# A change to a kernel

A Trainium2 kernel in raw Bass. Each change is traced through the code before it is run; then its result is given, and at the end why.

## The inputs

The reference program's inputs, by name, type and shape:

~~~text
L0_attn_x: float32 [2, 1024, 256]
L0_attn_wq: float32 [256, 256]
L0_attn_wk: float32 [256, 256]
L0_attn_wv: float32 [256, 256]
L0_attn_wo: float32 [256, 256]
L0_attn_fq1_w: float32 [16, 16]
L0_attn_fq1_b: float32 [16]
L0_attn_fq2_w: float32 [16, 16]
L0_attn_fq2_b: float32 [16]
L0_attn_fk1_w: float32 [16, 16]
L0_attn_fk1_b: float32 [16]
L0_attn_fk2_w: float32 [16, 16]
L0_attn_fk2_b: float32 [16]
L0_attn_norm_w: float32 [16]
L0_ffn_ln1_w: float32 [256]
L0_ffn_wq: float32 [256, 2048]
L0_ffn_wk: float32 [256, 512]
L0_ffn_wv: float32 [256, 512]
L0_ffn_wo: float32 [2048, 256]
L0_ffn_ln2_w: float32 [256]
L0_ffn_gate_w: float32 [256, 8]
L0_ffn_w1: float32 [8, 256, 1024]
L0_ffn_w2: float32 [8, 1024, 256]
L0_ffn_w3: float32 [8, 256, 1024]
~~~

## The kernel

This version passes the check below. Parts that the changes do not touch are left out, as marked.

~~~python
from contextlib import ExitStack
import concourse.bass as bass
from concourse import mybir
F32 = mybir.dt.float32
F32R = mybir.dt.float32r
BF16 = mybir.dt.bfloat16
U32 = mybir.dt.uint32
ALU = mybir.AluOpType
ACT = mybir.ActivationFunctionType
AX = mybir.AxisListType
P = 128
D = 256
KB = D // P
BATCH, SEQ = 2, 1024
NT = BATCH * SEQ // P
TB = SEQ // P
DK = 16
HB = P // DK
NH, NKV, DH = 32, 8, 64
G = NH // NKV
E, F = 8, 1024
FB = F // P
TOPK = 2
NS = TOPK * NT + E - 1
UR = 3
assert NS % UR == 0
RUN = NS // UR
HALF = SEQ // 2
# ... lines 29 to 35 stand in the diff
STEP_ITEM = ["H0", "H1", "H2", "V2", "F0", "F1", "F2", "V1"]
def item_of(t):
    n, ct = divmod(t, TB)
    kind, i = STEP_ITEM[ct]
# ... lines 40 to 58 left out
def build(nc, a, out):
    ctx = ExitStack()
    with ctx:
        def sb(name, shape, dt=F32):
            return ctx.enter_context(nc.sbuf_tensor(name, shape, dt))
        def wait_alone(engine, sem, value):
            value = engine.to_reg(value)
            engine.wait_ge(S("constants_ready"), NCONST)
            engine.wait_ge(sem, value)
        def turned_bank(t, k):
            return wide[:, 2 * t + k, :] if t < 2 else bank[2 * (t - 2) + k][:]
        def score_bank(t, h):
            if t % TB < TB // 2:
                return wide[:, h, :]
# ... lines 73 to 78 stand in the diff
        def S(name):
            if name not in sems:
                sems[name] = ctx.enter_context(nc.semaphore(name))
            return sems[name]
        bank = [ctx.enter_context(nc.psum_tensor(f"bank{i}", [P, 512], F32)) for i in range(4)]
        wide = ctx.enter_context(nc.psum_tensor("wide", [P, 4, 512], F32))
        x_all = sb("x_all", [P, NT, D])
        acc = sb("acc", [P, NT, D])
        rT_all = sb("rT_all", [P, KB, NT * P])
        wo2 = sb("wo2", [P, NKV, 2, D])
# ... lines 89 to 94 stand in the diff
        def part(at, n, pattern, **dims):
            return arena[:, at:at + n].rearrange(pattern, **dims)
        w_size = KB * F
        w1_e = [part((3 * u) * w_size, w_size, "p (k f) -> p k f", k=KB) for u in range(UR)]
        w3_e = [part((3 * u + 1) * w_size, w_size, "p (k f) -> p k f", k=KB) for u in range(UR)]
        w2_e = [part((3 * u + 2) * w_size, w_size, "p (f d) -> p f d", f=FB) for u in range(UR)]
        wnat = part(0, 4 * KB * D, "p (w k d) -> p w k d", w=4, k=KB)
        small = sb("small", [DK, 4 * DK + 5])
        rep = sb("rep", [DK, HB, DK])
        bd = sb("bd", [P, HB, DK])
        fdiagT = sb("fdiagT", [P, 4, HB, DK])
        wfeat = part(4 * KB * D, 4 * KB * D, "p (w k d) -> p w k d", w=4, k=KB)
        wvT = part(8 * KB * D, KB * D, "p (k d) -> p k d", k=KB)
        woT = part(9 * KB * D, KB * D, "p (k d) -> p k d", k=KB)
        smallr = sb("smallr", [P, 5])
        fbias = smallr[:, 0:4]
        normw = smallr[:, 4:5]
        fbias_q = sb("fbias_q", [P, 1])
        ln1 = sb("ln1", [P, KB])
        ln2 = sb("ln2", [P, KB])
# ... lines 115 to 122 stand in the diff
        def pair_tile(i):
            n = KB * BATCH * P
            return spare[:, i * n:(i + 1) * n].rearrange("p (k b c) -> p k b c", k=KB, b=BATCH)
        at = 14336
        def stage1(i):
            n = KB * BATCH * P
            return arena[:, at + i * n:at + (i + 1) * n]
        xn = stage1(0).rearrange("p (b d) -> p b d", b=BATCH)
        xnT = stage1(1).rearrange("p (k b c) -> p k b c", k=KB, b=BATCH)
        q1s = pair_tile(0)
        k1s = pair_tile(1)
        qT = pair_tile(2)
        kT = pair_tile(3)
        ktok = pair_tile(4)
        kvt = pair_tile(7)
        state = stage1(2).rearrange("p (k b c) -> p k b c", k=KB, b=BATCH)
        osq = pair_tile(5)
# ... lines 140 to 149 stand in the diff
        junk = stage1(7).rearrange("p (b d) -> p b d", b=BATCH)
        wq_g = sb("wq_g", [P, 2, KB, G * DH])
        wkv_g = sb("wkv_g", [P, 2, KB, 2 * DH])
        khi = sb("khi", [P, 3 * HALF], F32R)
# ... lines 154 to 157 left out
        probs = [part(i * G * SEQ, G * SEQ, "p (h m) -> p h m", h=G) for i in range(2)]
# ... lines 159 to 161 left out
        pT = [[part(2 * G * SEQ + (i * TB + m) * G * P, G * P, "p (o c) -> p (o c)", o=1) for m in range(TB)] for i in range(2)]
# ... lines 163 to 178 left out
        hrstd = sb("hrstd", [P, NT])
        hmean = sb("hmean", [P, NT, 2])
# ... lines 181 to 215 left out
        zeros = sb("zeros", [P, D])
# ... lines 217 to 222 left out
        xs = nc.dram_tensor("xs", (NS * P, D), F32, kind="Internal").ap()
# ... lines 224 to 278 left out
        def _(gp):
            nc.gpsimd.memset(ident[:], 0.0).then_inc(S("constants_ready"), 1)
            nc.gpsimd.memset(tri[:], 1.0).then_inc(S("constants_ready"), 1)
            nc.gpsimd.memset(headmask[:], 1.0).then_inc(S("constants_ready"), 1)
            nc.gpsimd.memset(eps[:], EPS).then_inc(S("constants_ready"), 1)
            nc.gpsimd.memset(neghalf[:], -0.5).then_inc(S("constants_ready"), 1)
            nc.gpsimd.iota(experts[:], [[1, E]], base=0, channel_multiplier=0,
                           allow_small_or_imprecise_dtypes=True).then_inc(S("constants_ready"), 1)
            nc.gpsimd.iota(hundreds[:], [[P, NT]], base=0, channel_multiplier=0,
                           allow_small_or_imprecise_dtypes=True).then_inc(S("constants_ready"), 1)
            nc.gpsimd.iota(slotno[:], [[1, NS]], base=0, channel_multiplier=0,
                           allow_small_or_imprecise_dtypes=True).then_inc(S("constants_ready"), 1)
            nc.gpsimd.memset(ones[:], 1.0).then_inc(S("constants_ready"), 1)
            nc.gpsimd.memset(zeros[:], 0.0).then_inc(S("constants_ready"), 1)
            nc.gpsimd.memset(restart[:], 1.0).then_inc(S("constants_ready"), 1)
            nc.gpsimd.memset(change[:], 0.0).then_inc(S("constants_ready"), 1)
            nc.gpsimd.memset(starts[:], 0.0).then_inc(S("constants_ready"), 1)
            gp.wait_ge(S("constants_ready"), 13)
            nc.gpsimd.affine_select(out=ident[:], in_=ident[:], compare_op=ALU.not_equal, fill=1.0, base=0,
                                    pattern=[[-1, P]], channel_multiplier=1).then_inc(S("constants_ready"), 1)
            nc.gpsimd.affine_select(out=tri[:], in_=tri[:], compare_op=ALU.is_ge, fill=0.0, base=0,
                                    pattern=[[1, P]], channel_multiplier=-1).then_inc(S("constants_ready"), 1)
            nc.gpsimd.affine_select(out=headmask[:], in_=headmask[:], compare_op=ALU.is_ge, fill=0.0, base=0,
                                    pattern=[[-DK, HB]], channel_multiplier=1).then_inc(S("constants_ready"), 1)
            nc.gpsimd.memset(restart[:, :, 0:1], 0.0).then_inc(S("constants_ready"), 1)
            nc.gpsimd.memset(starts[:, 0:NS:RUN], 1.0).then_inc(S("constants_ready"), 1)
            gp.wait_ge(S("constants_ready"), 18)
            nc.gpsimd.affine_select(out=headmask[:], in_=headmask[:], compare_op=ALU.is_ge, fill=0.0, base=DK - 1,
                                    pattern=[[DK, HB]], channel_multiplier=-1).then_inc(S("constants_ready"), 1)
# ... lines 308 to 315 stand in the diff
            def x_power(part):
                gp.wait_ge(S("ve_x"), part + 1)
# ... lines 318 to 340 stand in the diff
                cols = slice(place_in_half(n, half), place_in_half(n, half) + HALF)
                gp.wait_ge(S("khi_ready"), i + 1)
                if i:
                    gp.wait_ge(S("k_doubled"), i)
                nc.gpsimd.tensor_copy(khi[DH:P, cols], khi[0:DH, cols]).then_inc(S("khi_doubled"), 1)
                gp.wait_ge(S("khi_doubled"), i + 1)
                gp.wait_ge(S("klo_ready"), i + 1)
                nc.gpsimd.tensor_copy(klo[DH:P, cols], klo[0:DH, cols]).then_inc(S("k_doubled"), 1)
            gp.wait_ge(S("rT_ready"), TB)
            nc.gpsimd.memset(causal, 0.0).then_inc(S("causal_cleared"), 1)
            gp.wait_ge(S("causal_cleared"), 1)
            nc.gpsimd.affine_select(out=causal[:, SEQ - P:SEQ], in_=causal[:, SEQ - P:SEQ], compare_op=ALU.is_ge, fill=MASKED, base=0,
                                    pattern=[[-1, P]], channel_multiplier=1).then_inc(S("causal_ready"), 1)
            gp.wait_ge(S("causal_ready"), 1)
            double(0, 0)
            doubled = 1
            for t in range(TILES + 1):
                item = item_of(t - 1) if t else None
                if item and item[1] == 0:
                    if t > 1:
                        gp.wait_ge(S("rinv_spread"), t - 1)
                    double(item[0], item[2])
                    doubled += 1
                if t:
                    gp.wait_ge(S("k_doubled"), doubled)
                    gp.wait_ge(S("rinv_ready"), t)
                    nc.gpsimd.tensor_copy(spread[(t - 1) % 2].rearrange("p x (u d) -> p x u d", u=2),
                                          rinv[:, (t - 1) % 2].rearrange("p (u x o) -> p x u o", x=2, o=1).to_broadcast([P, 2, 2, DH])).then_inc(S("rinv_spread"), 1)
            gp.wait_ge(S("k_doubled"), 2 * NSEQ)
            power(0, NT, hrstd[:], hve[:], "ve_h", "rstd_h")
            gp.wait_ge(S("t_ready"), 1)
            gp.wait_ge(S("rows_known"), 1)
            gp.wait_ge(S("xs_zeroed"), 16)
# ... lines 374 to 378 left out
            with gp.Fori(0, NS // UR) as it:
                for u in range(UR):
                    gp.wait_ge(S(f"y_ready{u}"), it + 1)
                    gp.dma_start(ys_v[:, bass.ds(it + u * RUN, 1)].rearrange("p o d -> p (o d)"), y_sb[u][:]).then_inc(S(f"ys_stored{u}"), 16)
            for u in range(UR):
                gp.wait_ge(S(f"ys_stored{u}"), 16 * (NS // UR))
            for t in range(NT):
                for k in range(TOPK):
                    nc.gpsimd.indirect_dma_start(out=yg[:, t, k], out_offset=None, in_=ys,
                                                 in_offset=bass.IndirectOffsetOnAxis(ap=rowi[:, k, t:t + 1], axis=0)).then_inc(S(f"gathered{t // 4}"), 16)
        @block.scalar
        def _(act):
            act.dma_start(x_all[:], a["L0_attn_x"].rearrange("b (t p) d -> p (b t) d", p=P)).then_inc(S("x_loaded"), 16)
            act.wait_ge(S("small_psum"), 1)
            nc.scalar.copy(smallr[:], bank[3][:, 4 * DK:4 * DK + 5]).then_inc(S("smallr_ready"), 1)
            act.wait_ge(S("smallr_ready"), 1)
            nc.scalar.activation(fbias_q[:], smallr[:, 0:1], ACT.Copy, scale=DK ** -0.5).then_inc(S("fbias_q_ready"), 1)
            act.wait_ge(S("fbias_q_ready"), 1)
            act.wait_ge(S("wT_psum"), 1)
            nc.scalar.copy(wvT, bank[2][:].rearrange("p (k d) -> p k d", k=KB)).then_inc(S("wT_ready"), 1)
            act.wait_ge(S("wT_psum"), 2)
            nc.scalar.activation(woT, bank[3][:].rearrange("p (k d) -> p k d", k=KB), ACT.Copy, scale=normw).then_inc(S("wT_ready"), 1)
            for n in range(4):
                act.wait_ge(S("wfeat_psum"), n + 1)
# ... lines 403 to 475 stand in the diff
                    return
                at = place_in_half(n, half)
                src = bank_of(item)
                act.wait_ge(S("projected"), n * 6 + half * 3 + i + 1)
                if i == 0:
                    nc.scalar.copy(khi[0:DH, at:at + HALF], src[0:DH]).then_inc(S("khi_ready"), 1)
                    nc.scalar.copy(vT[:, half * HALF:(half + 1) * HALF], src[DH:P]).then_inc(S("vT_ready"), 1)
                else:
                    for u in range(2):
                        ins = nc.scalar.activation(qhl[0:DH, 2 * (i - 1) + u, at:at + HALF], src[u * DH:(u + 1) * DH], ACT.Copy, scale=DH ** -0.5)
                    ins.then_inc(S("qhi_ready"), 1)
            def exponent(t, h):
                w = (t % TB + 1) * P
                act.wait_ge(S("nmax_ready"), G * t + h + 1)
                nc.scalar.activation(probs[t % 2][:, h, 0:w], probs[t % 2][:, h, 0:w], ACT.Exp, bias=nmax[:, t % 2, h:h + 1], scale=-1.0,
                                     accum_out=rsum[:, t % 2, h:h + 1]).then_inc(S("exp_done"), 1)
            def evacuate_part(t, p):
                for m in third(t, p):
                    j = blocks_before(t) + m
                    if j % 2 == 0:
                        act.wait_ge(S("pT_psum"), j + 1)
                        nc.scalar.copy(*turned_to(t, m)).then_inc(S("pT_even"), 1)
# ... lines 498 to 537 left out
            with act.Fori(0, NS // UR) as it:
                for u in range(UR):
# ... lines 540 to 547 left out
                    nc.scalar.copy(y_sb[u][:], bank[u][:, 0:D]).then_inc(S(f"y_ready{u}"), 1)
            for quarter in range(4):
                cols = slice(quarter * (NT // 4), (quarter + 1) * (NT // 4))
                act.wait_ge(S("mean_f"), quarter + 1)
                nc.scalar.activation(hve[:, cols], hmean[:, cols, 1], ACT.Sqrt, bias=eps[:, 0:1]).then_inc(S("std_f"), 1)
        @block.vector
        def _(v):
            v.wait_ge(S("constants_ready"), NCONST)
            v.wait_ge(S("small_psum"), 1)
            v.wait_ge(S("smallr_ready"), 1)
            for n in range(4):
                ins = nc.vector.tensor_tensor(fdiagT[:, n], bank[3][:, n * DK:(n + 1) * DK].rearrange("p (o e) -> p o e", o=1).to_broadcast([P, HB, DK]),
                                              headmask[:].rearrange("p (h o) -> p h o", o=1).to_broadcast([P, HB, DK]), ALU.mult)
            ins.then_inc(S("fdiag_ready"), 1)
            v.wait_ge(S("ln_loaded"), 16 * (2 * KB + 1))
            for k in range(KB):
                ins = nc.vector.tensor_scalar(gate[:, k], gate[:, k], ln2[:, k:k + 1], None, ALU.mult)
            ins.then_inc(S("gate_ready"), 1)
            v.wait_ge(S("x_loaded"), 16)
            def x_statistics(part):
                tiles = [i for i in range(NT) if (i % TB > 0) == part]
                for i in tiles:
                    ins = nc.vector.bn_stats(stf[:, i], x_all[:, i])
                ins.then_inc(S("ve_x_st"), 1)
                v.wait_ge(S("ve_x_st"), part + 1)
                for i in tiles:
                    ins = nc.vector.bn_aggr(hmean[:, i], stf[:, i])
# ... lines 575 to 674 stand in the diff
                src = bank_of(item)
                at = 0 if i == "V" else place_in_half(n, half)
                if i == "V":
                    v.wait_ge(S("v2_psum"), 2 * n + half + 1)
                    nc.vector.tensor_copy(vt[:, n % 2, half * TB // 2:(half + 1) * TB // 2], src[:, 0:TB // 2 * DH].rearrange("p (t d) -> p t d", d=DH)).then_inc(S("v2_ready"), 1)
                elif i == 0:
                    v.wait_ge(S("khi_ready"), n * 2 + half + 1)
                    v.wait_ge(S("vT_ready"), n * 2 + half + 1)
                    nc.vector.tensor_tensor(klo[0:DH, at:at + HALF], src[0:DH], khi[0:DH, at:at + HALF].bitcast(F32), ALU.subtract).then_inc(S("klo_ready"), 1)
                else:
                    v.wait_ge(S("qhi_ready"), n * 4 + half * 2 + i)
                    for u in range(2):
                        h = 2 * (i - 1) + u
                        ins = nc.vector.scalar_tensor_tensor(out=qhl[DH:P, h, at:at + HALF], in0=src[u * DH:(u + 1) * DH], scalar=DH ** -0.5,
                                                             in1=qhl[0:DH, h, at:at + HALF].bitcast(F32), op0=ALU.mult, op1=ALU.subtract)
                    ins.then_inc(S("qlo_ready"), 1)
            def maximum(t, h):
                w = (t % TB + 1) * P
                v.wait_ge(S("scores2"), G * t + h + 1)
                nc.vector.tensor_tensor_reduce(out=probs[t % 2][:, h, 0:w], in0=score_bank(t, h)[:, 0:w], in1=causal[:, SEQ - w:SEQ], scale=-1.0, scalar=-MASKED,
                                               op0=ALU.add, op1=ALU.min, accum_out=nmax[:, t % 2, h:h + 1]).then_inc(S("nmax_ready"), 1)
# ... lines 696 to 703 left out
            for t in range(TILES + 2):
# ... lines 705 to 725 left out
                if weighing:
                    n, ct = divmod(t - 2, TB)
                    v.wait_ge(S("proj2"), t - 1)
                    at = acc[:, n % BATCH * TB + ct]
# ... lines 730 to 810 left out
            for quarter in range(4):
# ... lines 812 to 827 left out
                nc.vector.reciprocal(hrstd[:, tiles[0]:tiles[-1] + 1], hve[:, tiles[0]:tiles[-1] + 1]).then_inc(S("rstd_f"), 1)
                v.wait_ge(S("rstd_f"), quarter + 1)
                for i in tiles:
                    nc.vector.tensor_scalar(acc[:, i], acc[:, i], hmean[:, i, 0:1], hrstd[:, i:i + 1], ALU.subtract, ALU.mult).then_inc(S("fn_ready"), 1)
                for i in tiles:
                    v.wait_ge(S("fn_ready"), i + 1)
                    nc.vector.tensor_tensor(x_all[:, i], x_all[:, i], acc[:, i], ALU.add).then_inc(S("out_ready"), 1)
        @block.tensor
        def _(pe):
            mm = nc.tensor.matmul
            pe.wait_ge(S("constants_ready"), NCONST)
            pe.wait_ge(S("small_loaded"), 16 * 9)
            mm(bank[3][:, 0:4 * DK + 5], rep[:].rearrange("p h e -> p (h e)"), small[:], start=True, stop=True).then_inc(S("small_psum"), 1)
# ... lines 841 to 848 left out
            for n in range(4):
                for k in range(KB):
                    for f in range(KB):
                        ins = mm(wide[:, n, (k * KB + f) * P:(k * KB + f + 1) * P], wnat[:, n // 2, f, k * P:(k + 1) * P],
                                 fdiagT[:, n].rearrange("p h e -> p (h e)"), start=True, stop=True)
# ... lines 854 to 860 stand in the diff
                            ins = nc.tensor.transpose(to[:, (k * BATCH + b) * P:(k * BATCH + b + 1) * P], src(k, b), ident[:])
                    ins.then_inc(S(given), 1)
                def feature(to, n, given):
                    for f in range(KB):
                        for k in range(KB):
# ... lines 866 to 878 stand in the diff
                        for m in range(3):
                            for j in range(4):
                                dst = bank[2][j * 32:(j + 1) * 32, (k * BATCH + b) * P:(k * BATCH + b + 1) * P]
# ... lines 882 to 924 stand in the diff
                    for b in range(BATCH):
                        for k in range(KB):
# ... lines 927 to 963 stand in the diff
                if i == "V":
                    pe.wait_ge(S("v2_ready"), 2 * n + half + 1)
                elif i == 0:
# ... lines 967 to 976 left out
            def project(item):
# ... lines 978 to 991 left out
                for k in range(KB):
                    w = wkv_g[:, g % 2, k] if i == 0 else wq_g[:, g % 2, k, (i - 1) * P:i * P]
                    at = b * SEQ + half * HALF
# ... lines 995 to 1005 left out
            def score(t, h):
                n, ct = divmod(t, TB)
                if ct == 0 and h == 0:
                    pe.wait_ge(S("k_doubled"), n * 2 + 1)
                    pe.wait_ge(S("qlo_ready"), n * 4 + 1)
                if ct == 0 and h == 2:
                    pe.wait_ge(S("qlo_ready"), n * 4 + 2)
                if ct == TB // 2 and h == 0:
                    pe.wait_ge(S("k_doubled"), n * 2 + 2)
                    pe.wait_ge(S("qlo_ready"), n * 4 + 4)
                if t:
                    pe.wait_ge(S("nmax_ready"), scores_read(t, h))
                w = (ct + 1) * P
                at = place_in_half(n, ct >= TB // 2) + ct % (TB // 2) * P
                q = qhl[:, h, at:at + P]
                for half in range(1 if w <= HALF else 2):
                    lo, cols = place_in_half(n, half), min(w - half * HALF, HALF)
                    dst = score_bank(t, h)[:, half * HALF:half * HALF + cols]
                    mm(dst, q, khi[:, lo:lo + cols], start=True, stop=False)
                    ins = mm(dst, q, klo[:, lo:lo + cols], start=False, stop=True)
                ins.then_inc(S("scores2"), 1)
# ... lines 1027 to 1146 left out
~~~

## The check

Each version is built for the chip and then run in the instruction-level simulator with its race detector on. The run must end, and the outputs must be finite and agree with the reference within bounds. A version can fail by a data race, a semaphore race, a deadlock, NaN or inf, wrong values, a read of memory that it has not written, or a refusal by the build. The simulator fills memory that was never written with NaN and refuses most reads of bytes that still belong to an earlier tile. The race detector takes semaphore waits and drains, with what follows from them, as order. Queue order serves between TensorE's matmuls and transposes, except in the row-tile case below; on another engine it does not order a compute instruction's write after an earlier compute instruction's read, whatever the distance. It also counts as data races, when nothing orders them, two engines on one PSUM bank and 32-partition quadrant, reads included; two matmuls from different row tiles of one tiling mode into one bank and quadrant; and two Pool instructions in which different Q7 cores both read or both write the same 16 partitions, the cores being counted from each operand's start partition. A wait on an engine's compute instruction covers its earlier compute instructions. Most reads of SBUF or PSUM bytes last written under another tensor's name are refused, padding included.

## Change 1, to the kernel above

~~~diff
--- before.py
+++ after.py
@@ -29,7 +29,9 @@
 PAIRS = TB * (TB + 1) // 2
 EPS = 1e-5
 MASKED = -1e30
-NCONST = 23
+NCONST = 25
+ROWS = 4
+HR = HB // ROWS
 ROUTED = 13
 NSEQ = NKV * BATCH
 TILES = NSEQ * TB
@@ -73,6 +75,8 @@
             return wide[:, 2 * (h % 2):2 * (h % 2) + 2, :].rearrange("p a b -> p (a b)")
         def x_pairs(x, s):
             return x[:].rearrange("p (b t) d -> p b t d", b=BATCH)[:, :, bass.ds(s, 1)].rearrange("p b o d -> p b (o d)")
+        def x_pairs_of(x, s):
+            return x[:].rearrange("p (b t) -> p b t", b=BATCH)[:, :, s:s + 1]
         def x_part(x, part):
             return x[:].rearrange("p (b t) -> p b t", b=BATCH)[:, :, 1:TB] if part else x[:].rearrange("p (b t) -> p b t", b=BATCH)[:, :, 0:1]
         sems = {}
@@ -89,6 +93,8 @@
         ident = sb("ident", [P, P])
         tri = sb("tri", [P, P])
         headmask = sb("headmask", [P, HB])
+        rowmask = sb("rowmask", [P, HR])
+        rowpairs = sb("rowpairs", [P, 2 * HR])
         experts = sb("experts", [P, E])
         neghalf = sb("neghalf", [P, 1])
         arena = sb("arena", [P, UR * 3 * KB * F])
@@ -115,8 +121,9 @@
         gate = sb("gate", [P, KB, E])
         at = 10 * KB * D
         n = KB * BATCH * HB * P
-        qx = part(at, n, "p (k b h c) -> p k b h c", k=KB, b=BATCH, h=HB)
-        sm = part(at + n, n, "p (k b h c) -> p k b h c", k=KB, b=BATCH, h=HB)
+        qx = part(at, n // ROWS, "p (k b h c) -> p k b h c", k=KB, b=BATCH, h=HR)
+        aos = part(at + n // ROWS, BATCH * D, "p (b d) -> p b d", b=BATCH)
+        sm = part(at + n, n, "p (k j b h c) -> p k j b h c", k=KB, j=ROWS, b=BATCH, h=HR)
         vp = part(at + 2 * n, BATCH * 2 * D, "p (b j c e) -> p b j c e", b=BATCH, c=4, e=DK)
         vpad = part(at + 2 * n, BATCH * 2 * D, "p (b k j r e) -> p b k j r e", b=BATCH, k=KB, r=2, e=2 * DK)
         spare = wo2[:].rearrange("p g j d -> p (g j d)")
@@ -140,10 +147,13 @@
         orstd = stage1(3)
         oms = stage1(4)
         onT = pair_tile(6)
+        xnmr = sb("xnmr", [P, NT])
         st6 = sb("st6", [P, BATCH, 6])
         mv = sb("mv", [P, BATCH, 2])
-        ve = sb("ve", [P, BATCH])
-        rstd = sb("rstd", [P, BATCH])
+        ve = sb("ve", [P, 3, BATCH])
+        rstd = sb("rstd", [P, 3, BATCH])
+        ves = {name: ve[:, i] for i, name in enumerate(("ao", "x1", "y"))}
+        rstds = {name: rstd[:, i] for i, name in enumerate(("ao", "x1", "y"))}
         aon = stage1(5).rearrange("p (b d) -> p b d", b=BATCH)
         rn = stage1(6).rearrange("p (b d) -> p b d", b=BATCH)
         ysum = sb("ysum", [P, BATCH])
@@ -308,8 +318,11 @@
             nc.gpsimd.tensor_copy(rep[:], ident[0:DK, 0:DK].rearrange("p (o e) -> p o e", o=1).to_broadcast([DK, HB, DK])).then_inc(S("constants_ready"), 1)
             nc.gpsimd.memset(vp[:], 0.0).then_inc(S("constants_ready"), 1)
             nc.gpsimd.memset(state[:], 0.0).then_inc(S("constants_ready"), 1)
+            gp.wait_ge(S("constants_ready"), NCONST - 3)
+            nc.gpsimd.tensor_scalar(bd[:], headmask[:].rearrange("p (h o) -> p h o", o=1).to_broadcast([P, HB, DK]), 1.0 / DK, None, ALU.mult).then_inc(S("constants_ready"), 1)
+            nc.gpsimd.tensor_tensor(rowpairs[:], headmask[:, 0:2 * HR], headmask[:, 2 * HR:4 * HR], ALU.add).then_inc(S("constants_ready"), 1)
             gp.wait_ge(S("constants_ready"), NCONST - 1)
-            nc.gpsimd.tensor_scalar(bd[:], headmask[:].rearrange("p (h o) -> p h o", o=1).to_broadcast([P, HB, DK]), 1.0 / DK, None, ALU.mult).then_inc(S("constants_ready"), 1)
+            nc.gpsimd.tensor_tensor(rowmask[:], rowpairs[:, 0:HR], rowpairs[:, HR:2 * HR], ALU.add).then_inc(S("constants_ready"), 1)
             def power(i, n, dst, src, asked, given):
                 gp.wait_ge(S(asked), i + 1)
                 nc.gpsimd.tensor_tensor(dst, src, neghalf[:].to_broadcast([P, n]), ALU.pow).then_inc(S(given), 1)
@@ -318,23 +331,29 @@
                 dst = x_part(hrstd, part)
                 nc.gpsimd.tensor_tensor(dst, x_part(hve, part), neghalf[:].rearrange("p (o t) -> p o t", o=1).to_broadcast(dst.shape), ALU.pow).then_inc(S("rstd_x"), 1)
             x_power(0)
-            def pair_step(s, front, back):
+            def pair_step(s):
+                front, mid, back = s < TB, 1 <= s <= TB, 2 <= s <= TB + 1
+                if back:
+                    power(s - 2, BATCH, rstds["ao"], ves["ao"], "ve_ao", "rstd_ao")
+                    gp.wait_ge(S("aon_ready"), s - 1)
+                    xb = x_pairs(x_all, s - 2)
+                    nc.gpsimd.tensor_tensor(xb, xb, aon, ALU.add).then_inc(S("x1_ready"), 1)
+                if mid and s < TB:
+                    gp.wait_ge(S("o_psum"), s)
+                    gp.wait_ge(S("kvt_ready"), s)
+                    nc.gpsimd.tensor_tensor(state, state, kvt, ALU.add).then_inc(S("state_ready"), 1)
                 if front:
                     gp.wait_ge(S("qT_ready"), s + 1)
-                    if front and back:
-                        gp.wait_ge(S("scores1"), 4 * s)
-                    for b in range(BATCH):
-                        nc.gpsimd.tensor_tensor(qx[:, 0, b], qT[:, 0, b:b + 1, :].to_broadcast([P, HB, P]),
-                                                headmask[:].rearrange("p (h o) -> p h o", o=1).to_broadcast([P, HB, P]),
-                                                ALU.mult).then_inc(S("qx0_ready"), 1)
+                    if s:
+                        gp.wait_ge(S("scores1"), 2 * s - 1)
+                    nc.gpsimd.tensor_tensor(qx[:, 0].rearrange("p b h c -> p h b c"), qT[:, 0].rearrange("p (o b) c -> p o b c", o=1).to_broadcast([P, HR, BATCH, P]),
+                                            rowmask[:].rearrange("p (h o q) -> p h o q", o=1, q=1).to_broadcast([P, HR, BATCH, P]), ALU.mult).then_inc(S("qx0_ready"), 1)
                 if back:
-                    for name in ("ao", "x1", "y"):
-                        power(s - 1, BATCH, rstd[:], ve[:], "ve_" + name, "rstd_" + name)
-            pair_step(0, True, False)
+                    power(s - 2, BATCH, rstds["x1"], ves["x1"], "ve_x1", "rstd_x1")
+                    power(s - 2, BATCH, rstds["y"], ves["y"], "ve_y", "rstd_y")
             x_power(1)
-            with gp.Fori(1, TB) as s:
-                pair_step(s, True, True)
-            pair_step(TB, False, True)
+            for s in range(TB + 2):
+                pair_step(s)
             gp.dma_start(xs.rearrange("(s p) d -> p s d", p=P), zeros[:].rearrange("p (o d) -> p o d", o=1).to_broadcast([P, NS, D])).then_inc(S("xs_zeroed"), 16)
             def double(n, half):
                 i = n * 2 + half
@@ -403,73 +422,88 @@
                 nc.scalar.copy(wfeat[:, n], wide[:, n, :].rearrange("p (k d) -> p k d", k=KB)).then_inc(S("wfeat_ready"), 1)
             def whole(x):
                 return x.rearrange("p k b c -> p (k b c)")
-            def pair_step(s, front, back):
+            def normal_x(s):
+                act.wait_ge(S("xnmr_ready"), 1 if s == 0 else 2)
+                if s:
+                    act.wait_ge(S("xnT_psum"), s)
+                xt, nmrs, stds = x_pairs(x_all, s), x_pairs_of(xnmr, s), x_pairs_of(hrstd, s)
+                for b in range(BATCH):
+                    ins = nc.scalar.activation(xn[:, b], xt[:, b], ACT.Identity, scale=stds[:, b], bias=nmrs[:, b])
+                ins.then_inc(S("xn_ready"), 1)
+            def pair_step(s):
+                front, mid, back, last = s < TB, 1 <= s <= TB, 2 <= s <= TB + 1, 3 <= s
                 if front:
                     act.wait_ge(S("xnT_psum"), s + 1)
-                    if back:
+                    if s:
                         act.wait_ge(S("v_psum"), s)
                     nc.scalar.copy(whole(xnT[:]), bank[3][:]).then_inc(S("xnT_ready"), 1)
-                if back:
+                if last:
+                    act.wait_ge(S("rT_psum"), s - 2)
+                    for k in range(KB):
+                        ins = nc.scalar.activation(rT_all[:, k].rearrange("p (b t c) -> p b t c", b=BATCH, t=TB)[:, :, s - 3],
+                                                   bank[1][:, k * BATCH * P:(k + 1) * BATCH * P].rearrange("p (b c) -> p b c", b=BATCH), ACT.Copy, scale=ln1[:, k:k + 1])
+                    ins.then_inc(S("rT_ready"), 1)
+                if front:
+                    act.wait_ge(S("q1_psum"), s + 1)
+                    if s:
+                        act.wait_ge(S("qT_ready"), s)
+                    nc.scalar.activation(whole(q1s), bank[0][:], ACT.Identity, bias=fbias_q[:, 0:1], scale=DK ** -0.5).then_inc(S("q1_ready"), 1)
+                if mid:
                     act.wait_ge(S("o_psum"), s)
-                    if front:
+                    if s > 1:
                         act.wait_ge(S("oms_psum"), s - 1)
                     nc.scalar.activation(whole(osq), bank[2][:], ACT.Square).then_inc(S("osq_ready"), 1)
-                if front:
-                    act.wait_ge(S("q1_psum"), s + 1)
-                    if back:
-                        act.wait_ge(S("qT_ready"), s)
-                    nc.scalar.activation(whole(q1s), bank[0][:], ACT.Identity, bias=fbias_q[:, 0:1], scale=DK ** -0.5).then_inc(S("q1_ready"), 1)
-                if back:
                     act.wait_ge(S("oms_psum"), s)
-                    if front:
+                    if s > 1:
                         act.wait_ge(S("orstd_ready"), s - 1)
                     nc.scalar.activation(oms[:], bank[3][:], ACT.Sqrt, bias=eps[:, 0:1]).then_inc(S("oms_ready"), 1)
                 if front:
+                    act.wait_ge(S("qT_ready"), s + 1)
+                    if s:
+                        act.wait_ge(S("scores1"), 2 * s)
+                    for h in range(HR):
+                        ins = nc.scalar.activation(qx[:, 1, :, h], qT[:, 1], ACT.Copy, scale=rowmask[:, h:h + 1])
+                    ins.then_inc(S("qx1_ready"), 1)
                     act.wait_ge(S("k1_psum"), s + 1)
-                    if back:
+                    if s:
                         act.wait_ge(S("kT_ready"), s)
                     nc.scalar.activation(whole(k1s), bank[0][:], ACT.Identity, bias=fbias[:, 2:3]).then_inc(S("k1_ready"), 1)
-                    act.wait_ge(S("qT_ready"), s + 1)
-                    if back:
-                        act.wait_ge(S("scores1"), 4 * s)
-                    for h in range(HB):
-                        ins = nc.scalar.activation(qx[:, 1, :, h], qT[:, 1], ACT.Copy, scale=headmask[:, h:h + 1])
-                    ins.then_inc(S("qx1_ready"), 1)
                     act.wait_ge(S("v_psum"), s + 1)
-                    if back:
+                    if s:
                         act.wait_ge(S("kv_psum"), s)
+                        act.wait_ge(S("o_psum"), s)
                     for b in range(BATCH):
                         ins = nc.scalar.copy(vp[:, b, :, 0:4:3], bank[3][:, b * D:(b + 1) * D].rearrange("p (j r e) -> p j r e", r=2, e=DK))
                     ins.then_inc(S("v_ready"), 1)
                     act.wait_ge(S("ktok_psum"), s + 1)
                     nc.scalar.copy(whole(ktok), bank[1][:]).then_inc(S("ktok_ready"), 1)
                 if back:
-                    tile = x_pairs(acc, s - 1)
-                    act.wait_ge(S("y_ready"), s)
-                    if front:
-                        act.wait_ge(S("yss_ready"), s - 1)
+                    tile = x_pairs(acc, s - 2)
+                    act.wait_ge(S("y_ready"), s - 1)
                     for b in range(BATCH):
                         ins = nc.scalar.activation(junk[:, b], tile[:, b], ACT.Square, accum_out=ysum[:, b:b + 1])
                     ins.then_inc(S("yss_ready"), 1)
-                    wait_alone(act, S("rstd_y"), s)
-                    if front:
-                        act.wait_ge(S("rT_psum"), s - 1)
+                if mid:
+                    act.wait_ge(S("ao_psum"), s)
+                    if s > 1:
+                        act.wait_ge(S("aon_ready"), s - 1)
+                    nc.scalar.copy(aos, bank[0][:].rearrange("p (b d) -> p b d", b=BATCH)).then_inc(S("aos_ready"), 1)
+                if s + 1 < TB:
+                    normal_x(s + 1)
+                if back:
+                    act.wait_ge(S("rstd_y"), s - 1)
+                    if last:
+                        act.wait_ge(S("rT_psum"), s - 2)
                     for b in range(BATCH):
-                        ins = nc.scalar.activation(rn[:, b], tile[:, b], ACT.Copy, scale=rstd[:, b:b + 1])
+                        ins = nc.scalar.activation(rn[:, b], tile[:, b], ACT.Copy, scale=rstds["y"][:, b:b + 1])
                     ins.then_inc(S("r_ready"), 1)
-                    act.wait_ge(S("rT_psum"), s)
-                    for k in range(KB):
-                        ins = nc.scalar.activation(rT_all[:, k].rearrange("p (b t c) -> p b t c", b=BATCH, t=TB)[:, :, bass.ds(s - 1, 1)].rearrange("p b o c -> p b (o c)"),
-                                                   bank[1][:, k * BATCH * P:(k + 1) * BATCH * P].rearrange("p (b c) -> p b c", b=BATCH), ACT.Copy, scale=ln1[:, k:k + 1])
-                    ins.then_inc(S("rT_ready"), 1)
             act.wait_ge(S("constants_ready"), NCONST)
             nc.scalar.activation(junk[:, 0, 0:1], eps[:], ACT.Sqrt).then_inc(S("sqrt_loaded"), 1)
             act.wait_ge(S("sqrt_loaded"), 1)
             act.wait_ge(S("ln_loaded"), 16 * (2 * KB + 1))
-            pair_step(0, True, False)
-            with act.Fori(1, TB) as s:
-                pair_step(s, True, True)
-            pair_step(TB, False, True)
+            normal_x(0)
+            for s in range(TB + 3):
+                pair_step(s)
             def evacuate(item):
                 n, i, half = item
                 if i == "V":
@@ -575,100 +609,89 @@
                 ins.then_inc(S("ve_x_mv"), 1)
                 v.wait_ge(S("ve_x_mv"), part + 1)
                 nc.vector.tensor_scalar(x_part(hve, part), x_part(hmean[:, :, 1], part), EPS, None, ALU.add).then_inc(S("ve_x"), 1)
+            def x_shift(part):
+                v.wait_ge(S("rstd_x"), part + 1)
+                nc.vector.scalar_tensor_tensor(out=x_part(xnmr, part), in0=x_part(hmean[:, :, 0], part), scalar=-1.0, in1=x_part(hrstd, part),
+                                               op0=ALU.mult, op1=ALU.mult).then_inc(S("xnmr_ready"), 1)
             x_statistics(0)
-            v.wait_ge(S("rstd_x"), 1)
+            x_shift(0)
+            x_statistics(1)
+            x_shift(1)
             def variance(i, src, name):
                 for b in range(BATCH):
                     ins = nc.vector.bn_stats(st6[:, b], src[:, b])
                 ins.then_inc(S(f"ve_{name}_st"), 1)
-                wait_alone(v, S(f"ve_{name}_st"), i)
+                v.wait_ge(S(f"ve_{name}_st"), i)
                 for b in range(BATCH):
                     ins = nc.vector.bn_aggr(mv[:, b], st6[:, b])
                 ins.then_inc(S(f"ve_{name}_mv"), 1)
                 v.wait_ge(S(f"ve_{name}_mv"), i)
-                nc.vector.tensor_scalar(ve[:], mv[:, :, 1], EPS, None, ALU.add).then_inc(S("ve_" + name), 1)
-            def pair_step(s, front, back):
-                def mask(half):
-                    v.wait_ge(S("scores1"), 4 * s + half + 1)
-                    nc.vector.tensor_tensor(sm[:, half // 2, half % 2],
-                                            wide[:, 2 * (half % 2):2 * (half % 2) + 2].rearrange("p a (h c) -> p (a h) c", c=P),
-                                            tri[:].rearrange("p (o c) -> p o c", o=1).to_broadcast([P, HB, P]), ALU.mult).then_inc(S("sm_ready"), 1)
-                if front:
-                    xt, means, stds = x_pairs(x_all, s), x_pairs(hmean, s), hrstd[:].rearrange("p (b t) -> p b t", b=BATCH)[:, :, bass.ds(s, 1)]
-                    if back:
-                        v.wait_ge(S("xnT_psum"), s)
+                nc.vector.tensor_scalar(ves[name], mv[:, :, 1], EPS, None, ALU.add).then_inc(S("ve_" + name), 1)
+            def mask(s, half):
+                k, jj = half // 2, half % 2
+                v.wait_ge(S("scores1"), 2 * s + k + 1)
+                nc.vector.tensor_tensor(sm[:, k, 2 * jj:2 * jj + 2].rearrange("p j b h c -> p (j b h) c"),
+                                        wide[:, 2 * jj:2 * jj + 2].rearrange("p a (h c) -> p (a h) c", c=P),
+                                        tri[:].rearrange("p (o c) -> p o c", o=1).to_broadcast([P, HB, P]), ALU.mult).then_inc(S("sm_ready"), 1)
+            def pair_step(s):
+                front, mid, back = s < TB, 1 <= s <= TB, 2 <= s <= TB + 1
+                halves = orstd[:].rearrange("p (k c) -> p k c", k=KB), oms[:].rearrange("p (k c) -> p k c", k=KB)
+                if mid:
+                    mask(s - 1, 2)
+                    mask(s - 1, 3)
+                if back:
+                    i = s - 1
+                    xb, yb = x_pairs(x_all, s - 2), x_pairs(acc, s - 2)
+                    v.wait_ge(S("aos_ready"), i)
+                    variance(i, aos, "ao")
+                    v.wait_ge(S("rstd_ao"), i)
                     for b in range(BATCH):
-                        ins = nc.vector.tensor_scalar(xn[:, b], xt[:, b], means[:, b, 0:1], stds[:, b], ALU.subtract, ALU.mult)
-                    ins.then_inc(S("xn_ready"), 1)
-                    if not back:
-                        x_statistics(1)
-                if back:
-                    v.wait_ge(S("o_psum"), s)
-                    v.wait_ge(S("kvt_ready"), s)
-                    nc.vector.tensor_tensor(state[:], state[:], kvt, ALU.add).then_inc(S("state_ready"), 1)
-                halves = orstd[:].rearrange("p (k c) -> p k c", k=KB), oms[:].rearrange("p (k c) -> p k c", k=KB)
-                if back:
-                    v.wait_ge(S("oms_ready"), s)
-                    nc.vector.reciprocal(halves[0][:, 0], halves[1][:, 0])
+                        ins = nc.vector.tensor_scalar(aon[:, b], aos[:, b], mv[:, b, 0:1], rstds["ao"][:, b:b + 1], ALU.subtract, ALU.mult)
+                    ins.then_inc(S("aon_ready"), 1)
                 if front:
                     v.wait_ge(S("q1_ready"), s + 1)
                     v.wait_ge(S("q2_psum"), s + 1)
                     nc.vector.scalar_tensor_tensor(out=whole(qT), in0=bank[1][:], scalar=fbias[:, 1:2], in1=whole(q1s),
                                                    op0=ALU.add, op1=ALU.mult).then_inc(S("qT_ready"), 1)
                 if back:
-                    nc.vector.reciprocal(halves[0][:, 1], halves[1][:, 1]).then_inc(S("orstd_ready"), 1)
-                    v.wait_ge(S("orstd_ready"), s)
-                    nc.vector.tensor_tensor(whole(onT), bank[2][:], orstd[:], ALU.mult).then_inc(S("onT_ready"), 1)
+                    v.wait_ge(S("x1_ready"), i)
+                    variance(i, xb, "x1")
+                if mid:
+                    v.wait_ge(S("oms_ready"), s)
+                    for k in range(KB):
+                        ins = nc.vector.reciprocal(halves[0][:, k], halves[1][:, k])
+                    ins.then_inc(S("orstd_ready"), 1)
                 if front:
                     v.wait_ge(S("k1_ready"), s + 1)
                     v.wait_ge(S("k2_psum"), s + 1)
                     nc.vector.scalar_tensor_tensor(out=whole(kT), in0=bank[1][:], scalar=fbias[:, 3:4], in1=whole(k1s),
                                                    op0=ALU.add, op1=ALU.mult).then_inc(S("kT_ready"), 1)
+                if mid:
+                    v.wait_ge(S("orstd_ready"), s)
+                    nc.vector.tensor_tensor(whole(onT), bank[2][:], orstd[:], ALU.mult).then_inc(S("onT_ready"), 1)
                 if back:
-                    xb, yb = x_pairs(x_all, s - 1), x_pairs(acc, s - 1)
-                    wait_alone(v, S("ao_psum"), s)
-                    ao = bank[0][:].rearrange("p (b d) -> p b d", b=BATCH)
-                    variance(s, ao, "ao")
+                    v.wait_ge(S("rstd_x1"), i)
+                    for b in range(BATCH):
+                        ins = nc.vector.tensor_scalar(yb[:, b], xb[:, b], mv[:, b, 0:1], rstds["x1"][:, b:b + 1], ALU.subtract, ALU.mult)
+                    ins.then_inc(S("y_ready"), 1)
+                if front:
+                    mask(s, 0)
+                    mask(s, 1)
                 if back:
-                    v.wait_ge(S("rstd_ao"), s)
-                    for b in range(BATCH):
-                        ins = nc.vector.tensor_scalar(aon[:, b], ao[:, b], mv[:, b, 0:1], rstd[:, b:b + 1], ALU.subtract, ALU.mult)
-                    ins.then_inc(S("aon_ready"), 1)
-                    v.wait_ge(S("aon_ready"), s)
-                    nc.vector.tensor_tensor(xb, xb, aon[:], ALU.add).then_inc(S("x1_ready"), 1)
-                    wait_alone(v, S("x1_ready"), s)
-                    variance(s, xb, "x1")
-                if front:
-                    mask(0)
-                if back:
-                    v.wait_ge(S("rstd_x1"), s)
-                    for b in range(BATCH):
-                        ins = nc.vector.tensor_scalar(yb[:, b], xb[:, b], mv[:, b, 0:1], rstd[:, b:b + 1], ALU.subtract, ALU.mult)
-                    ins.then_inc(S("y_ready"), 1)
-                if front:
-                    mask(1)
-                if back:
-                    v.wait_ge(S("yss_ready"), s)
-                    nc.vector.tensor_scalar(ve[:], ysum[:], 1.0 / D, EPS, ALU.mult, ALU.add).then_inc(S("ve_y"), 1)
-                if front:
-                    mask(2)
+                    v.wait_ge(S("yss_ready"), i)
+                    nc.vector.tensor_scalar(ves["y"], ysum[:], 1.0 / D, EPS, ALU.mult, ALU.add).then_inc(S("ve_y"), 1)
                 if front:
                     v.wait_ge(S("kv_psum"), s + 1)
-                    if back:
+                    if s:
                         v.wait_ge(S("state_ready"), s)
                     nc.vector.tensor_tensor(kvt.rearrange("p k b (h e) -> p (k b) h e", h=HB),
                                             bank[2][:].rearrange("p (k h e) -> p k h e", k=KB * BATCH, h=HB),
                                             headmask[:].rearrange("p (o h q) -> p o h q", o=1, q=1).to_broadcast([P, KB * BATCH, HB, DK]),
                                             ALU.mult).then_inc(S("kvt_ready"), 1)
-                if front:
-                    mask(3)
             def whole(x):
                 return x.rearrange("p k b c -> p (k b c)")
-            pair_step(0, True, False)
-            v.wait_ge(S("rstd_x"), 2)
-            with v.Fori(1, TB) as s:
-                pair_step(s, True, True)
-            pair_step(TB, False, True)
+            for s in range(TB + 2):
+                pair_step(s)
             v.wait_ge(S("rT_psum"), TB)
             def low_part(item):
                 n, i, half = item
@@ -854,7 +877,7 @@
                 ins.then_inc(S("wfeat_psum"), 1)
             pe.wait_ge(S("wT_ready"), 2)
             pe.wait_ge(S("wfeat_ready"), 4)
-            def pair_step(s, front, back):
+            def pair_step(s, front, mid, last):
                 def turn(to, src, given):
                     for k in range(KB):
                         for b in range(BATCH):
@@ -866,13 +889,14 @@
                             ins = mm(to[:, f * BATCH * P:(f + 1) * BATCH * P], wfeat[:, n, k, f * P:(f + 1) * P],
                                      xnT[:, k].rearrange("p b c -> p (b c)"), start=(k == 0), stop=(k == KB - 1))
                     ins.then_inc(S(given), 1)
-                def score(half):
-                    k, b = half // 2, half % 2
-                    pe.wait_ge(S("qx0_ready" if k == 0 else "qx1_ready"), 2 * s + b + 1 if k == 0 else s + 1)
-                    if back or half >= 2:
-                        pe.wait_ge(S("sm_ready"), 4 * s + half - 1)
-                    for j in range(2):
-                        ins = mm(wide[:, 2 * b + j, :], kT[:, k, b], qx[:, k, b, j * 4:(j + 1) * 4].rearrange("p h c -> p (h c)"), start=True, stop=True)
+                def score(k):
+                    pe.wait_ge(S("qx0_ready" if k == 0 else "qx1_ready"), s + 1)
+                    if s or k:
+                        pe.wait_ge(S("sm_ready"), 4 * s + 2 * k)
+                    for b in range(BATCH):
+                        for j in range(ROWS):
+                            rows = slice(j * P // ROWS, (j + 1) * P // ROWS)
+                            ins = mm(wide[:, j, b * HR * P:(b + 1) * HR * P], kT[rows, k, b], qx[rows, k, b].rearrange("p h c -> p (h c)"), start=True, stop=True)
                     ins.then_inc(S("scores1"), 1)
                 def output(k):
                     for b in range(BATCH):
@@ -882,43 +906,57 @@
                                 if m == 0:
                                     mm(dst, state[:, k, b, j * 32:(j + 1) * 32], qT[:, k, b], start=True, stop=False)
                                 else:
-                                    ins = mm(dst, vpad[:, b, k, j, m - 1], sm[:, k, b, 2 * j + m - 1], start=False, stop=(m == 2))
+                                    ins = mm(dst, vpad[:, b, k, j, m - 1], sm[:, k, j, b, m - 1], start=False, stop=(m == 2))
                     return ins
-                if back:
+                if mid:
                     pe.wait_ge(S("sm_ready"), 4 * s - 2)
                     pe.wait_ge(S("v_ready"), s)
                     pe.wait_ge(S("kvt_ready"), s)
-                    if front:
+                    if s > 1:
                         pe.wait_ge(S("state_ready"), s - 1)
-                    else:
-                        pe.wait_ge(S("state_ready"), TB - 1)
                     output(0)
                 if front:
                     pe.wait_ge(S("xn_ready"), s + 1)
-                    if back:
+                    if s:
                         pe.wait_ge(S("v_ready"), s)
                     turn(bank[3], lambda k, b: xn[:, b, k * P:(k + 1) * P], "xnT_psum")
-                if back:
+                if last:
+                    pe.wait_ge(S("r_ready"), s - 2)
+                    if s <= TB:
+                        pe.wait_ge(S("ktok_ready"), s)
+                    turn(bank[1], lambda k, b: rn[:, b, k * P:(k + 1) * P], "rT_psum")
+                if front:
+                    pe.wait_ge(S("xnT_ready"), s + 1)
+                    if s > 1:
+                        pe.wait_ge(S("aos_ready"), s - 1)
+                    feature(bank[0], 0, "q1_psum")
+                if mid:
                     pe.wait_ge(S("sm_ready"), 4 * s)
                     output(1).then_inc(S("o_psum"), 1)
                 if front:
-                    pe.wait_ge(S("xnT_ready"), s + 1)
-                    if back:
-                        pe.wait_ge(S("aon_ready"), s - 1)
-                    feature(bank[0], 0, "q1_psum")
-                if back:
+                    if last:
+                        pe.wait_ge(S("rT_ready"), s - 2)
+                    if s:
+                        pe.wait_ge(S("ktok_ready"), s)
+                    feature(bank[1], 1, "q2_psum")
+                if mid:
                     pe.wait_ge(S("osq_ready"), s)
                     mm(bank[3][:], bd[:].rearrange("p h e -> p (h e)"), osq.rearrange("p k b c -> p (k b c)"), start=True, stop=True).then_inc(S("oms_psum"), 1)
-                if front:
-                    if back:
-                        pe.wait_ge(S("rT_ready"), s - 1)
-                    feature(bank[1], 1, "q2_psum")
                 if front:
                     pe.wait_ge(S("q1_ready"), s + 1)
                     feature(bank[0], 2, "k1_psum")
                     pe.wait_ge(S("qT_ready"), s + 1)
                     feature(bank[1], 3, "k2_psum")
-                if back:
+                    if mid:
+                        pe.wait_ge(S("oms_ready"), s)
+                    for b in range(BATCH):
+                        for k in range(KB):
+                            ins = mm(bank[3][:, b * D:(b + 1) * D], xnT[:, k, b], wvT[:, k], start=(k == 0), stop=(k == KB - 1))
+                    ins.then_inc(S("v_psum"), 1)
+                    pe.wait_ge(S("kT_ready"), s + 1)
+                    turn(bank[1], lambda k, b: kT[:, k, b], "ktok_psum")
+                    score(0)
+                if mid:
                     pe.wait_ge(S("onT_ready"), s)
                     if front:
                         pe.wait_ge(S("k1_ready"), s + 1)
@@ -927,37 +965,16 @@
                             ins = mm(bank[0][:, b * D:(b + 1) * D], onT[:, k, b], woT[:, k], start=(k == 0), stop=(k == KB - 1))
                     ins.then_inc(S("ao_psum"), 1)
                 if front:
-                    if back:
-                        pe.wait_ge(S("oms_ready"), s)
-                    for b in range(BATCH):
-                        for k in range(KB):
-                            ins = mm(bank[3][:, b * D:(b + 1) * D], xnT[:, k, b], wvT[:, k], start=(k == 0), stop=(k == KB - 1))
-                    ins.then_inc(S("v_psum"), 1)
-                if front:
-                    pe.wait_ge(S("kT_ready"), s + 1)
-                    turn(bank[1], lambda k, b: kT[:, k, b], "ktok_psum")
-                    score(0)
-                    score(1)
-                    score(2)
                     pe.wait_ge(S("ktok_ready"), s + 1)
                     pe.wait_ge(S("v_ready"), s + 1)
-                    if back:
-                        pe.wait_ge(S("onT_ready"), s)
                     for k in range(KB):
                         for b in range(BATCH):
                             ins = mm(bank[2][:, (k * BATCH + b) * P:(k * BATCH + b + 1) * P], ktok[:, k, b],
                                      vp[:, b, 4 * k:4 * (k + 1), 0:4:3], start=True, stop=True)
                     ins.then_inc(S("kv_psum"), 1)
-                    score(3)
-                if back:
-                    pe.wait_ge(S("r_ready"), s)
-                    if front:
-                        pe.wait_ge(S("ktok_ready"), s + 1)
-                    turn(bank[1], lambda k, b: rn[:, b, k * P:(k + 1) * P], "rT_psum")
-            pair_step(0, True, False)
-            with pe.Fori(1, TB) as s:
-                pair_step(s, True, True)
-            pair_step(TB, False, True)
+                    score(1)
+            for s in range(TB + 3):
+                pair_step(s, s < TB, 1 <= s <= TB, s >= 3)
             pe.wait_ge(S("rT_ready"), TB)
             def wait_taken(item):
                 n, i, half = item
~~~

### Trace

1. Hunks in order.
 - Constants: `NCONST` 23 to 25, `ROWS` 4, `HR` 2; `x_pairs_of` added.
 - New tensors `rowmask`, `rowpairs`, `xnmr`; `ve` and `rstd` gain three rows.
 - `qx` shrinks, `aos` takes freed arena columns, `sm` becomes (k j b h c).
 - Pool: mask building; a pair step with state add, residual add, three powers, one `qx0`.
 - Scalar: takes over `xn` and the `aos` evacuation; `rT` evacuation moves two steps later; `wait_alone` goes.
 - Vector: `x_shift`; masks 2 and 3 of pair s-1 open step s; back work handles pair s-2.
 - Tensor: scores in four row tiles, `scores1` twice per pair, reordered step, loops unrolled.

2. Constants. Thirteen, then five to 18, then the second headmask select, `rep`, `vp` and `state` give 22. `NCONST - 3` is 22, `bd` makes 23, `rowpairs` 24, the wait for 24 covers it, `rowmask` makes 25. Counts agree, all increments are Pool's, and every operand starts at partition 0.

3. Is `rowmask` right? `rowpairs` is headmask columns 0:4 plus 4:8; `rowmask` adds its halves. Column h is one where (p // 16) % 2 = h. In rows 32j to 32j+31 this selects head 2j + h.

4. Arena sums. `n` = 2*2*8*128 = 4096. `at` = 5120; `qx` needs 2*2*2*128 = 1024 = n // 4; `aos` takes 6144 to 6656; `sm` starts at 9216; `vp` fills 13312 to 14336, where `stage1` starts. No overlap. All carry the name `arena`.

5. Score layout. Row tile j multiplies `kT[rows, k, b]` by `qx[rows, k, b]` into `wide[:, j, b*256:(b+1)*256]`. `mask` reads banks 2jj and 2jj+1, flattening (a, 4 blocks) against (j b h): eight blocks in the same order. `output` reads `sm[:, k, j, b, m - 1]` with `vpad[:, b, k, j, m - 1]`, head 2j+m-1. Values match.

6. Do row tiles share a bank? The Trainium skill's PSUM page says writes from different row tiles into one bank and quadrant collide. Tile j writes only bank j of `wide`, for both b. Starts at 0, 32, 64 and 96 are the legal row tile positions. The second `start=True` in a bank clears bits, not data, and nothing accumulates there.

7. `wide` reuse. `score(0)` of pair s waits `sm_ready` 4s: 4 at s=1, all masks of pair 0. `score(1)` waits 4s+2, masks 0 and 1 of pair s. Vector's masks 2, 3 open step s+1, reaching 4s+4. `sm[:, 0]` is rewritten after `scores1` 2s+1, which follows `output(0)` of pair s-1 on TensorE; `sm[:, 1]` similarly. Closed.

8. `qx` and `qT`. Pool rewrites `qx[:, 0]` after `scores1` 2s-1, the previous `score(0)`; Scalar rewrites `qx[:, 1]` after 2s, the previous `score(1)`. Vector rewrites `qT` after `q2_psum` s+1, issued after both scores of pair s-1 (which waited for both qx builds) and after `output(1)`. Pool's operand has free shape 2, 2, 128, three dimensions, as in its existing `spread` copy.

9. State. `output(0)` at step s waits `state_ready` s-1; Pool adds at s = 1..7 after `o_psum` s and `kvt_ready` s. At s=8 TensorE asks for 7, and 7 exist. Pool's own previous write is covered because `o_psum` s follows TensorE's wait on `state_ready` s-1. `kvt` is rewritten only after `state_ready` s.

10. PSUM banks in step s.
 - Bank 3: xnT after `v_ready` s, `oms` after `xnT_ready` or `v_ready`, v after `oms_ready`.
 - Bank 1: rT after `ktok_ready` s, q2 after `rT_ready` s-2, then `qT_ready`, then `kT_ready`. At s=9 no ktok wait is made, but `r_ready` 7 comes from Scalar step 8, after that step's rT evacuation.
 - Bank 0: q1 after `aos_ready` s-1; at s=1, `xnT_ready` 2 follows the `k1s` copy. At s=8 the only wait placed right at ao is `onT_ready` 8. Could it overwrite bank 0 while `aos` of step 7 is read? Vector waits `aos_ready` 7 before producing that onT, so no.
 - Bank 2: kv after `onT_ready` s, outputs after `kvt_ready`, and onT follows osq through `oms_ready`.

11. The removed `yss_ready` wait on Scalar. `junk` and `ysum` are rewritten at step s+1. Scalar waited `rstd_y` in step s, and that follows Pool's power, Vector's `ve_y` and its `yss_ready` wait, so both the old write and Vector's read are covered.

12. Shared `mv` and `st6` on Vector. The x1 `bn_aggr` rewrites `mv` after `aon` read it: `x1_ready` follows `aon_ready`. The next ao `bn_aggr` must follow `yb`'s read: `aos_ready` s comes from Scalar after its wait for `y_ready` s-1. `ves["y"]` is rewritten after `yss_ready`, behind Scalar's earlier `rstd_y` wait. `orstd` is rewritten after `oms_ready` s, which descends from TensorE work after `onT_ready` s-1. All closed.

13. `xn`. Scalar reads `hrstd` and `xnmr` after `xnmr_ready` 1 or 2; that count follows `rstd_x`. `xn` is rewritten after `xnT_psum` s. `x_all` is updated by Pool only after `aon`, descended from Scalar's later `aos`. The value is x*rstd - mean*rstd. `bias` and `scale` are [P, 1].

14. Deadlock walk, middle step s=4. TensorE: output(0), xnT, rT (`r_ready` 2 from Scalar step 3), q1 (`aos_ready` 3), output(1), q2, `oms`. Vector: masks, ao of pair 2, qT; Pool supplies `rstd_ao`, x1, state, `qx0`, then `rstd_x1`. Vector's oms, kT, onT, y and masks 0, 1 need neither ao nor kv of this step. Scalar reaches ktok without ao, so TensorE reaches kv. `yss` precedes `aos` and needs `y_ready` 3, which needs neither ao nor kv. No cycle.

15. Ends. Step 0 needs no back waits. Steps 8 to 10 finish mid, back and last; `rT_ready` reaches 8 over s=3..10. Unseen waits on `scores1`, `qx0_ready` or `state_ready` totals would matter, but none is printed.

16. Space grows by only a few hundred bytes at most; the total cannot be formed from the printed lines.

17. Weighing: no fault followed from any printed line. The riskiest new access is the row-tiled score into `wide`, closed by one bank per row tile and `sm_ready` 4s + 2k. Next is the tail ao into bank 0, closed through `aos_ready` before `onT_ready`. The forecast is a pass, with leftover doubt in unseen counts.

Verdict before the run: it passes the check (chance of passing: 80 in 100).

### Result

The version passed the check. It also gave the right result on a Trainium2 chip.

## Why change 1 passed

A near version failed with a data race:

~~~text
RaceCondition: Single-core race (core 0)
WRITE(ve) without proper synchronization with prior op READ(ve) which is Pool instruction #41, but this WRITE is only synchronized with Pool instructions through #40.
Prior Instruction I-360 :  PL TensorTensor wait:S[ve_y]>=1 out=[dt.float32@rstd_set:[[2, 128], [1, 2]]] in=[dt.float32@ve_set:[[2, 128], [1, 2]], dt.float32@neghalf_set:[[1, 128], [0, 2]]] op=AluOpType.pow  update:S[rstd_y]++1
[cut]
~~~

From that version to this one (the hunks that bear on the fault; 3 others are left out):

~~~diff
--- before.py
+++ after.py
@@ -151,6 +151,8 @@
         st6 = sb("st6", [P, BATCH, 6])
         mv = sb("mv", [P, BATCH, 2])
-        ve = sb("ve", [P, BATCH])
-        rstd = sb("rstd", [P, BATCH])
+        ve = sb("ve", [P, 3, BATCH])
+        rstd = sb("rstd", [P, 3, BATCH])
+        ves = {name: ve[:, i] for i, name in enumerate(("ao", "x1", "y"))}
+        rstds = {name: rstd[:, i] for i, name in enumerate(("ao", "x1", "y"))}
         aon = stage1(5).rearrange("p (b d) -> p b d", b=BATCH)
         rn = stage1(6).rearrange("p (b d) -> p b d", b=BATCH)
@@ -333,5 +335,5 @@
                 front, mid, back = s < TB, 1 <= s <= TB, 2 <= s <= TB + 1
                 if back:
-                    power(s - 2, BATCH, rstd[:], ve[:], "ve_ao", "rstd_ao")
+                    power(s - 2, BATCH, rstds["ao"], ves["ao"], "ve_ao", "rstd_ao")
                     gp.wait_ge(S("aon_ready"), s - 1)
                     xb = x_pairs(x_all, s - 2)
@@ -348,9 +350,10 @@
                                             rowmask[:].rearrange("p (h o q) -> p h o q", o=1, q=1).to_broadcast([P, HR, BATCH, P]), ALU.mult).then_inc(S("qx0_ready"), 1)
                 if back:
-                    power(s - 2, BATCH, rstd[:], ve[:], "ve_x1", "rstd_x1")
-                    power(s - 2, BATCH, rstd[:], ve[:], "ve_y", "rstd_y")
+                    power(s - 2, BATCH, rstds["x1"], ves["x1"], "ve_x1", "rstd_x1")
+                    power(s - 2, BATCH, rstds["y"], ves["y"], "ve_y", "rstd_y")
             x_power(1)
             for s in range(TB + 2):
                 pair_step(s)
+            gp.dma_start(xs.rearrange("(s p) d -> p s d", p=P), zeros[:].rearrange("p (o d) -> p o d", o=1).to_broadcast([P, NS, D])).then_inc(S("xs_zeroed"), 16)
             def double(n, half):
                 i = n * 2 + half
@@ -624,5 +627,5 @@
                 ins.then_inc(S(f"ve_{name}_mv"), 1)
                 v.wait_ge(S(f"ve_{name}_mv"), i)
-                nc.vector.tensor_scalar(ve[:], mv[:, :, 1], EPS, None, ALU.add).then_inc(S("ve_" + name), 1)
+                nc.vector.tensor_scalar(ves[name], mv[:, :, 1], EPS, None, ALU.add).then_inc(S("ve_" + name), 1)
             def mask(s, half):
                 k, jj = half // 2, half % 2
@@ -677,5 +680,5 @@
                 if back:
                     v.wait_ge(S("yss_ready"), i)
-                    nc.vector.tensor_scalar(ve[:], ysum[:], 1.0 / D, EPS, ALU.mult, ALU.add).then_inc(S("ve_y"), 1)
+                    nc.vector.tensor_scalar(ves["y"], ysum[:], 1.0 / D, EPS, ALU.mult, ALU.add).then_inc(S("ve_y"), 1)
                 if front:
                     v.wait_ge(S("kv_psum"), s + 1)
~~~

The easiest place to break is the variance scratch. Three statistics (ao, x1, y) use it in every back step, Pool reads it, and Vector waits for only two of the three results: `rstd_ao` and `rstd_x1`. Scalar, not Vector, waits for `rstd_y`.

The near version kept one `ve`. The message names Pool's power with `wait:S[ve_y]>=1` as the reader and says the write was synchronized only through #40, one short of that read, #41. It does not name the writer; likely it is Vector's `ve_ao` write of the next step, s = 3. That write's wait, `aos_ready` 2, comes from Scalar's step 2, where the `aos` copy precedes the `rstd_y` wait. The `st6` and `mv` waits are Vector's own, so nothing there covers the y read.

`ve = sb("ve", [P, 3, BATCH])` with `ves` gives each statistic its own row, so the next `ve_ao` write no longer touches the row being read. Rewriting `ves["y"]` waits `yss_ready` 2, which Scalar issues in step 3 after its step 2 wait on `rstd_y` 1. The other two rows are rewritten after Vector's own `rstd_ao` and `rstd_x1` waits. The rule, from the check and the message: a write over bytes that another engine has read needs a wait that leads back past that read.

The trace in hindsight. The forecast was right. Steps 11 and 12 decided the place the near version exposes: "`ves["y"]` is rewritten after `yss_ready`, behind Scalar's earlier `rstd_y` wait" recounts correctly. Step 12 did not say that separate rows are what frees the next `ve_ao` write from that same read. The counts in steps 2, 4, 7, 9, 10 and 15 recount as written (25 constants, `sm` at 9216, `state_ready` 7, `r_ready` 7 at s = 9, eight `rT_ready`). Step 15 left unseen later waits open and step 16 left the space total open; the pass settles both for the simulator and the build, and the separate chip run gave the right result. Step 17 named the row-tiled scores as riskiest.

To carry over. When a wait for a scratch buffer's last reader moves to or stays on another engine, check each reuse of that buffer: the next writer's own waits must lead back past that read, or the uses need separate rows.
